# A change to a kernel

A Trainium2 kernel in Tile for eight cores. Each change is traced through the code before it is run; then its result is given, and at the end why.

## The inputs

From the reference program:

~~~python
kernel_name = 'mk_macaron_d1_jaxref_r8_0481f6'
_drawn_inputs = setup_float32
def setup_float32(seed: int=0):
    np.random.seed(seed)
    _w = jnp.asarray
    def _L0_attn_setup():
        import jax, jax.numpy as jnp
        import numpy as np
        key = jax.random.key(0)
        ks = jax.random.split(key, 6)
        B_, S, D, N = (8, 512, 128, 16)
        return {'x': jax.random.normal(ks[0], (B_, S, D), dtype=jnp.float32), 'A': jax.random.normal(ks[1], (N, N), dtype=jnp.float32), 'B': jax.random.normal(ks[2], (D, N), dtype=jnp.float32), 'C': jax.random.normal(ks[3], (N, D), dtype=jnp.float32), 'W_out': jax.random.normal(ks[4], (D, D), dtype=jnp.float32) * 0.02, 'b_out': jax.random.normal(ks[5], (D,), dtype=jnp.float32) * 0.02}
    _L0_attn_in = _L0_attn_setup()
    def _L0_ffn_setup():
        import jax, jax.numpy as jnp
        import numpy as np
        D_IN, D_HID = (128, 512)
        def _ternary(key, shape):
            return jax.random.randint(key, shape, -1, 2).astype(jnp.float32)
        def _tlin(x, w, s):
            return jnp.einsum('bsi,oi->bso', x, w) * s
        key = jax.random.key(0)
        ks = jax.random.split(key, 12)
        inv = lambda fan: 1.0 / np.sqrt(fan).astype(np.float32)
        return {'x': jax.random.normal(ks[0], (4, 256, D_IN), dtype=jnp.float32), 'w1_w': _ternary(ks[1], (D_HID, D_IN)), 'w1_s': jax.random.uniform(ks[2], (D_HID,), dtype=jnp.float32) * inv(D_IN), 'w2_w': _ternary(ks[3], (D_HID, D_IN)), 'w2_s': jax.random.uniform(ks[4], (D_HID,), dtype=jnp.float32) * inv(D_IN), 'h1_w': _ternary(ks[5], (D_HID, D_HID)), 'h1_s': jax.random.uniform(ks[6], (D_HID,), dtype=jnp.float32) * inv(D_HID), 'h2_w': _ternary(ks[7], (D_HID, D_HID)), 'h2_s': jax.random.uniform(ks[8], (D_HID,), dtype=jnp.float32) * inv(D_HID), 'w3_w': _ternary(ks[9], (D_IN, D_HID)), 'w3_s': jax.random.uniform(ks[10], (D_IN,), dtype=jnp.float32) * inv(D_HID)}
    _L0_ffn_in = _L0_ffn_setup()
    _d = {'L0_attn_x': _L0_attn_in['x'], 'L0_attn_A': _L0_attn_in['A'], 'L0_attn_B': _L0_attn_in['B'], 'L0_attn_C': _L0_attn_in['C'], 'L0_attn_W_out': _L0_attn_in['W_out'], 'L0_attn_b_out': _L0_attn_in['b_out'], 'L0_ffn_w1_w': _L0_ffn_in['w1_w'], 'L0_ffn_w1_s': _L0_ffn_in['w1_s'], 'L0_ffn_w2_w': _L0_ffn_in['w2_w'], 'L0_ffn_w2_s': _L0_ffn_in['w2_s'], 'L0_ffn_h1_w': _L0_ffn_in['h1_w'], 'L0_ffn_h1_s': _L0_ffn_in['h1_s'], 'L0_ffn_h2_w': _L0_ffn_in['h2_w'], 'L0_ffn_h2_s': _L0_ffn_in['h2_s'], 'L0_ffn_w3_w': _L0_ffn_in['w3_w'], 'L0_ffn_w3_s': _L0_ffn_in['w3_s']}
    _x0 = _d['L0_attn_x']
    _d['L0_attn_x'] = jax.random.normal(jax.random.fold_in(jax.random.key(0), 1), (8, 512, 128), dtype=_x0.dtype)
    del _x0
    return _d
def setup_float32(seed=0):
    import zlib
    import numpy as np
    out = dict(_drawn_inputs(seed))
    spreads = {}
    factors = {}
    for name, (base, spread) in spreads.items():
        noise = np.random.default_rng([zlib.crc32(name.encode()), seed]).standard_normal(out[name].shape)
        drawn = base * np.exp(spread * noise) if base else spread * noise
        out[name] = jnp.asarray(drawn.astype(out[name].dtype))
    for name, factor in factors.items():
        out[name] = (out[name] * factor).astype(out[name].dtype)
    return out
def setup_inputs():
    return {k: jnp.asarray(v).astype(jnp.bfloat16) for k, v in setup_float32(0).items()}
~~~

## The kernel

This version passes the check below.

~~~python
import concourse.bass as bass
from concourse import mybir
F32 = mybir.dt.float32
BF = mybir.dt.bfloat16
ACT = mybir.ActivationFunctionType
ALU = mybir.AluOpType
D = 128
S = 512
N = 16
L = 32
K = S // L
TR = 4
NT = L // TR
TT = K * TR
EPS = 1e-5
BIAS = 32
class Op:
    def __init__(self, eng, dur, fn, deps=(), prio=0.0, rel=0.0, alloc=None, frees=(), scan=False):
        self.eng, self.dur, self.fn, self.deps = eng, dur, fn, [d for d in deps if d is not None]
        self.prio, self.rel, self.alloc, self.frees, self.scan = prio, rel, alloc, frees, scan
        self.start = None
class Bank:
    def __init__(self, cls):
        self.cls, self.idx, self.users = cls, None, 0
LAT = {"pe": 0.20, "act": 0.175, "dve": 0.145, "pool": 0.08}
def place(ops, banks):
    free = {e: 0.0 for e in LAT}
    pools = {c: [(0.0, b) for b in bs] for c, bs in banks.items()}
    for o in ops:
        o.left = sum(1 for d in o.deps if d.start is None)
        o.kids = []
        for bk in o.frees:
            bk.users += 1
    for o in ops:
        for d in o.deps:
            d.kids.append(o)
    ready = [o for o in ops if o.left == 0]
    done = []
    def at(o):
        t = o.rel
        for d in o.deps:
            lat = 0.0 if (d.eng == o.eng == "pe") else LAT[d.eng]
            t = max(t, d.start + d.dur + lat)
        return t
    for o in ready:
        o.at = at(o)
    while ready:
        guard = {}
        for o in ready:
            if o.scan:
                t = max(o.at, free[o.eng])
                guard[o.eng] = min(guard.get(o.eng, 1e9), t)
                if o.eng == "pe":
                    guard["act"] = min(guard.get("act", 1e9), t + o.dur + LAT["pe"])
                else:
                    guard["pe"] = min(guard.get("pe", 1e9), t + o.dur + LAT["act"])
        best = None
        for o in ready:
            t = max(o.at, free[o.eng])
            if o.alloc is not None:
                p = pools[o.alloc.cls]
                if not p:
                    continue
                t = max(t, min(p)[0])
            g = guard.get(o.eng)
            if not o.scan and g is not None and t < g + 0.064 and t + o.dur > g + 0.005:
                t = g + (0.064 if o.eng == "act" else 0.012)
            key = (t, o.prio)
            if best is None or key < best[0]:
                best = (key, o)
        (t, _), o = best
        o.start = t
        free[o.eng] = t + o.dur
        if o.alloc is not None:
            p = pools[o.alloc.cls]
            m = min(p)
            p.remove(m)
            o.alloc.idx = m[1]
        for bk in o.frees:
            bk.users -= 1
            bk.end = max(getattr(bk, "end", 0.0), t + o.dur + LAT[o.eng])
            if bk.users == 0:
                pools[bk.cls].append((bk.end, bk.idx))
        ready.remove(o)
        done.append(o)
        for k in o.kids:
            k.left -= 1
            if k.left == 0:
                k.at = at(k)
                ready.append(k)
    assert len(done) == len(ops)
    return sorted(done, key=lambda o: o.start)
def input_shard_spec():
    return {"L0_attn_x": (("core_a", "core_b", "hbm"), None, None)}
def kernel(tc, ins, outs):
    nc = tc.nc
    x = ins["L0_attn_x"]
    out = outs[0]
    with tc.sbuf_pool(name="const", bufs=1) as cp, \
         tc.tile_pool(name="dr", bufs=1, space=bass.MemoryType.DRAM) as dp, \
         tc.psum_pool(name="ps", bufs=1) as pp:
        xs = cp.tile([128, NT // 2, D], BF, name="xs")
        xr = x[0].rearrange("(k m j) d -> k m j d", k=K, m=NT // 2)
        def load_x(m, eng):
            eng.dma_start(out=xs[:, m, :], in_=xr[:, m])
        def nat_tile(name, rows_per):
            w = ins[name]
            return cp.tile([128, rows_per, w.shape[1]], BF, name=name + "_n")
        def load_nat(name, eng, rows_per):
            t = nat_tile(name, rows_per)
            eng.dma_start(out=t[:], in_=ins[name][:, :].rearrange("(p b) i -> p b i", b=rows_per))
            return t
        def load_s(name, eng, b):
            s = ins[name]
            t = cp.tile([128, b], BF, name=name + "_n")
            eng.dma_start(out=t[:], in_=s[:].rearrange("(p b) -> p b", b=b))
            return t
        ones = cp.tile([128, 128], BF, name="ones")
        ident = cp.tile([128, 128], BF, name="ident")
        mhalf = cp.tile([128, 8], F32, name="mhalf")
        warm = cp.tile([128, 1], F32, name="warm")
        wrm = cp.tile([128, 512], BF, name="wrm")
        An = cp.tile([128, 128], BF, name="An")
        Cn = cp.tile([128, D], BF, name="Cn")
        Wo = cp.tile([D, D], BF, name="Wo")
        Cp = cp.tile([128, D], BF, name="Cp")
        BT = cp.tile([128, 128], BF, name="BT")
        hsA = cp.tile([128, NT, 2, K, TR], BF, name="hsA")
        hw = cp.tile([128, NT, K, TR], BF, name="hw")
        st0 = cp.tile([128, K + 1], BF, name="st0")
        st1 = cp.tile([128, K + 1], BF, name="st1")
        xnzA = cp.tile([128, NT, D], BF, name="xnzA")
        xnz = [xnzA[:, g, :] for g in range(NT)]
        hqA = cp.tile([128, 2 * NT, 5, TT], BF, name="hqA")
        ET = mybir.EngineType
        with tc.manual_schedule(engines={ET.DVE, ET.Activation, ET.Pool, ET.SP}):
            nc.vector.memset(wrm[:], 1.0)
            nc.gpsimd.memset(ones[:], 1.0)
            nc.vector.memset(mhalf[:], -0.5)
            load_x(0, nc.sync)
            w1s = load_s("L0_ffn_w1_s", nc.scalar, 4)
            w1n = load_nat("L0_ffn_w1_w", nc.sync, 4)
            w2s = load_s("L0_ffn_w2_s", nc.scalar, 4)
            w2n = load_nat("L0_ffn_w2_w", nc.sync, 4)
            nc.gpsimd.affine_select(out=ident[:], in_=ones[:], pattern=[[-1, 128]], base=0, channel_multiplier=1,
                                    compare_op=ALU.is_equal, fill=0.0)
            load_x(1, nc.scalar)
            h1n = load_nat("L0_ffn_h1_w", nc.sync, 4)
            nc.scalar.activation(warm[:], mhalf[:, 0:1], ACT.Gelu)
            h1s = load_s("L0_ffn_h1_s", nc.gpsimd, 4)
            h2s = load_s("L0_ffn_h2_s", nc.gpsimd, 4)
            w3s = load_s("L0_ffn_w3_s", nc.gpsimd, 1)
            h2n = load_nat("L0_ffn_h2_w", nc.sync, 4)
            load_x(2, nc.sync)
            w3n = load_nat("L0_ffn_w3_w", nc.sync, 1)
            load_x(3, nc.sync)
            for t in [An, BT, Cn, Cp, hw, st0, st1, xnzA, hsA]:
                nc.vector.memset(t[:], 0.0)
            hqp = hqA[:].rearrange("p (i h) b t -> p h i b t", h=2)
            for h in range(2):
                nc.vector.memset(hqp[:, h, :, 4 * (1 - h), :], 0.0)
            nc.vector.memset(hsA[BIAS:BIAS + 1], 1.0)
            nc.sync.dma_start(out=BT[:, 0:N], in_=ins["L0_attn_B"][:, :])
            nc.sync.dma_start(out=An[0:N, 0:N], in_=ins["L0_attn_A"][:, :])
            nc.sync.dma_start(out=Cn[0:N, :], in_=ins["L0_attn_C"][:, :])
            nc.sync.dma_start(out=Wo[:], in_=ins["L0_attn_W_out"][:, :])
            nc.sync.dma_start(out=Cp[BIAS:BIAS + 1, :], in_=ins["L0_attn_b_out"][:].rearrange("(o d) -> o d", o=1))
        bank = [pp.tile([128, 512], F32, name=f"bank{i}") for i in range(8)]
        for i in range(9):
            nc.tensor.matmul(bank[7][:], lhsT=wrm[:, 0:128], rhs=wrm[:], start=True, stop=True)
        perm = ident[:].rearrange("p (k h r) -> p h k r", k=K, h=2)
        permc = cp.tile([128, 2, K, TR], BF, name="permc")
        AT = cp.tile([128, 128], BF, name="AT")
        CT = cp.tile([D, 128], BF, name="CT")
        WoT = cp.tile([D, D], BF, name="WoT")
        x1 = cp.tile([128, NT // 2, D], F32, name="x1")
        xnT = cp.tile([D, NT, TT], BF, name="xnT")
        xT1 = cp.tile([D, NT // 2, 2, K, TR], BF, name="xT1")
        xT2 = cp.tile([D, NT, TT], BF, name="xT2")
        x2 = cp.tile([128, NT, D], F32, name="x2")
        WT = {n: cp.tile([128, c, b, 128], BF, name=n + "T")
              for n, c, b in (("w1", 1, 4), ("w2", 1, 4), ("h1", 4, 4), ("h2", 4, 4), ("w3", 4, 1))}
        ops = []
        T0 = 8.8
        def op(eng, dur, fn, deps=(), prio=0.0, rel=0.0, **kw):
            o = Op(eng, dur, fn, deps, prio, max(0.0, rel - T0), **kw)
            ops.append(o)
            return o
        def v(bk, *shape):
            t = bank[bk.idx]
            n = 1
            for d_ in shape:
                n *= d_
            ap = t[:, 0:n]
            if len(shape) == 2:
                return ap.rearrange("p (a b) -> p a b", a=shape[0])
            if len(shape) == 3:
                return ap.rearrange("p (a b c) -> p a b c", a=shape[0], b=shape[1])
            return ap
        MM = 0.027
        idr = 11.3
        def scale(sc, nb, name, rel, prio, extra=1.0):
            scf = cp.tile([128, nb], F32, name=name + "_sf")
            return scf, op("dve", 0.071, lambda: nc.vector.tensor_scalar(scf[:], sc[:], extra, None, ALU.mult),
                           rel=rel, prio=prio)
        def diags(scf, dep, nb, name, eng, prio):
            ds = []
            for b in range(nb):
                d = cp.tile([128, 128], BF, name=f"{name}_d{b}")
                e = nc.vector if eng == "dve" else nc.gpsimd
                ds.append((d, op(eng, 0.163 if eng == "dve" else 0.574,
                                 lambda d=d, b=b: e.tensor_scalar(d[:], ident[:], scf[:, b:b + 1], None, ALU.mult),
                                 [dep], prio, idr)))
            return ds
        def prep(n, nat, ds, cs, cls, act, rel, prio):
            t = WT[n]
            nin, nb = t.shape[1], t.shape[2]
            bk = Bank(cls)
            mm = []
            for i, c in enumerate(cs):
                for b in range(nb):
                    src = nat[:, b, :].rearrange("p (q c) -> p c q", c=nin)[:, c, :]
                    mm.append(op("pe", 0.054,
                                 lambda i=i, b=b, src=src: nc.tensor.matmul(v(bk, len(cs), nb, 128)[:, i, b, :], lhsT=src,
                                                                            rhs=ds[b][0][:], start=True, stop=True),
                                 [ds[b][1]] + mm[-1:], prio, rel, alloc=None if mm else bk))
            dst = t[:, cs[0]:cs[-1] + 1]
            if act:
                return op("act", 0.478, lambda: nc.scalar.copy(out=dst, in_=v(bk, len(cs), nb, 128)), mm, prio, frees=[bk])
            return op("dve", 0.598, lambda: nc.vector.tensor_copy(out=dst, in_=v(bk, len(cs), nb, 128)), mm, prio,
                      frees=[bk])
        def stats(src, sl, deps, prio, name, rel=0.0):
            st = cp.tile([128, 6], F32, name="st_" + name)
            mv = cp.tile([128, 2], F32, name="mv_" + name)
            rs = cp.tile([128, 1], F32, name="rs_" + name)
            o = op("dve", 0.2, lambda: nc.vector.bn_stats(out=st[sl, :], in_=src()), deps, prio, rel)
            o = op("dve", 0.075, lambda: nc.vector.bn_aggr(out=mv[sl, :], in_=st[sl, :]), [o], prio)
            o = op("dve", 0.069, lambda: nc.vector.tensor_scalar(mv[sl, 1:2], mv[sl, 1:2], EPS, None, ALU.add), [o], prio)
            o = op("pool", 0.505, lambda: nc.gpsimd.tensor_tensor(rs[sl, :], mv[sl, 1:2], mhalf[sl, 0:1], ALU.pow), [o],
                   prio)
            return mv, rs, o
        def ln_pair(m, prio, rel):
            mv, rs, o = stats(lambda: xs[:, m, :], slice(0, 128), [], prio, f"p{m}", rel)
            xn = cp.tile([128, D], BF, name=f"xnp{m}")
            bk = Bank("t")
            o = op("dve", 0.223, lambda: nc.vector.tensor_scalar(xn[:], xs[:, m, :], mv[:, 0:1], rs[:], ALU.subtract,
                                                                 ALU.mult), [o], prio)
            o = op("pe", 0.054, lambda: nc.tensor.matmul(v(bk, 2, K, TR), lhsT=xn[:], rhs=perm, start=True, stop=True),
                   [o], prio, idr, alloc=bk)
            return op("act", 0.158, lambda: nc.scalar.copy(out=xT1[:, m], in_=v(bk, 2, K, TR)), [o], prio, frees=[bk])
        def lnT(src, g, dst, deps, prio, name, frees=(), psum=True):
            sl = slice((g % 2) * TT, (g % 2) * TT + TT)
            mv, rs, o = stats(src, sl, deps, prio, name)
            bk = Bank("t")
            n = op("dve", 0.319 if psum else 0.256,
                   lambda: nc.vector.tensor_scalar(xnz[g][sl, :], src(), mv[sl, 0:1], rs[sl, :], ALU.subtract, ALU.mult),
                   [o], prio, frees=frees)
            o = op("pe", MM, lambda: nc.tensor.matmul(v(bk, TT), lhsT=xnz[g], rhs=ident[:, sl], start=True, stop=True),
                   [n], prio, alloc=bk)
            o = op("act", 0.104, lambda: nc.scalar.copy(out=dst, in_=v(bk, TT)), [o], prio, frees=[bk])
            return n, o
        def hidden(wname, wdeps, h, hdep, dst, prio):
            bk = Bank("h")
            mm = []
            for b in range(4):
                for c in range(4):
                    mm.append(op("pe", MM, lambda b=b, c=c: nc.tensor.matmul(
                        v(bk, 4, TT)[:, b, :], lhsT=WT[wname][:, c, b, :], rhs=h[:, c, :], start=(c == 0), stop=(c == 3)),
                        [hdep, wdeps[c]] + mm[-1:], prio, alloc=None if mm else bk))
            return op("act", 0.264, lambda: nc.scalar.activation(dst, v(bk, 4, TT), ACT.Gelu), mm, prio, frees=[bk])
        def ffn(g, i, xT, xdep, prio, res=None):
            ab = Bank("ab")
            mm = []
            for j in (0, 1):
                for b in range(4):
                    mm.append(op("pe", MM, lambda j=j, b=b: nc.tensor.matmul(
                        v(ab, 2, 4, TT)[:, j, b, :], lhsT=WT["w1" if j == 0 else "w2"][:, 0, b, :], rhs=xT,
                        start=True, stop=True), [xdep, (wd1, wd2)[j]] + mm[-1:], prio, alloc=None if mm else ab))
            th = cp.tile([128, 4, TT], F32, name=f"th{i}")
            u = cp.tile([128, 4, TT], F32, name=f"u{i}")
            h = cp.tile([128, 4, TT], BF, name=f"h{i}")
            hg = cp.tile([128, 4, TT], BF, name=f"hg{i}")
            hp = i % 2
            o = op("act", 0.264, lambda: nc.scalar.activation(th[:], v(ab, 2, 4, TT)[:, 0], ACT.Tanh, scale=0.5), mm, prio)
            o = op("dve", 0.335, lambda: nc.vector.scalar_tensor_tensor(u[:], th[:], 1.0, v(ab, 2, 4, TT)[:, 0], ALU.add,
                                                                        ALU.mult), [o], prio)
            o = op("dve", 0.335, lambda: nc.vector.tensor_tensor(h[:], u[:], v(ab, 2, 4, TT)[:, 1], ALU.mult), [o], prio,
                   frees=[ab])
            o = hidden("h1", wdh1, h, o, hg[:], prio)
            t = hqA[:, i]
            o = hidden("h2", wdh2, hg, o, t[:, hp:hp + 4, :], prio)
            z = Bank("z")
            last = None
            if res is not None:
                last = op("pe", 0.054, lambda: nc.tensor.matmul(v(z, D), lhsT=permc[:].rearrange("p h k r -> p (h k r)"),
                                                                rhs=xs[:, res, :], start=True, stop=False),
                          [o, operm], prio, alloc=z)
            for c in range(4):
                last = op("pe", 0.054, lambda c=c: nc.tensor.matmul(
                    v(z, D), lhsT=t[:, c:c + 2, :].rearrange("p a b -> p (a b)"), rhs=WT["w3"][:, c, 0, :],
                    start=(c == 0 and res is None), stop=(c == 3)),
                    [o, wd3] + ([last] if last else []), prio, alloc=None if last else z)
            return z, last
        c1, o1 = scale(w1s, 4, "w1", 12.0, 1)
        c2, o2 = scale(w2s, 4, "w2", 12.2, 2, 0.5)
        wd1 = prep("w1", w1n, diags(c1, o1, 4, "w1", "dve", 2), [0], "ab", True, 12.0, 2)
        lnp = {0: ln_pair(0, 4, 11.2)}
        wd2 = prep("w2", w2n, diags(c2, o2, 4, "w2", "dve", 5), [0], "ab", True, 12.6, 5)
        operm = op("dve", 0.102, lambda: nc.vector.tensor_copy(out=permc[:], in_=perm), [], 60, idr)
        ch1, oh1 = scale(h1s, 4, "h1", 13.2, 10)
        dh1 = diags(ch1, oh1, 4, "h1", "dve", 11)
        ch2, oh2 = scale(h2s, 4, "h2", 13.6, 10)
        dh2 = diags(ch2, oh2, 4, "h2", "pool", 12)
        wdh1 = [prep("h1", h1n, dh1, [c], "h", c % 2 == 0, 14.9, 20) for c in range(4)]
        wdh2 = [prep("h2", h2n, dh2, [c], "z" if c % 2 else "t", c % 2 == 0, 16.5, 30) for c in range(4)]
        cw3, ow3 = scale(w3s, 1, "w3", 15.0, 31, 0.5)
        dw3 = diags(cw3, ow3, 1, "w3", "dve", 32)
        wd3 = prep("w3", w3n, dw3, range(4), "z", True, 17.0, 40)
        order = list(range(1, NT)) + [0]
        def P1(g):
            return 100 + 10 * order.index(g)
        for m in range(1, NT // 2):
            lnp[m] = ln_pair(m, P1(2 * m) - 21, (0, 13.2, 16.7, 17.4)[m])
        bA = Bank("t")
        oA = op("pe", 0.054, lambda: nc.tensor.matmul(v(bA, 128), lhsT=An[:], rhs=ident[:], start=True, stop=True), [], 90,
                17.6, alloc=bA)
        oA = op("dve", 0.198, lambda: nc.vector.tensor_copy(out=AT[:], in_=v(bA, 128)), [oA], 90, frees=[bA])
        nt_done, x1_done = {}, {}
        for g in order:
            m, hp = divmod(g, 2)
            sl = slice(hp * TT, hp * TT + TT)
            z, o = ffn(g, g, xT1[:, m, hp].rearrange("d k r -> d (k r)"), lnp[m], P1(g), m)
            n, nt_done[g] = lnT(lambda z=z, sl=sl: v(z, D)[sl, :], g, xnT[:, g, :], [o], P1(g), f"a{g}", [z])
            x1_done[g] = op("act", 0.158, lambda z=z, sl=sl, m=m: nc.scalar.copy(out=x1[sl, m, :], in_=v(z, D)[sl, :]),
                            [n], P1(g) + 5, frees=[z])
        bC, bW, bP = Bank("t"), Bank("t"), Bank("t")
        oC = op("pe", 0.054, lambda: nc.tensor.matmul(v(bC, 128), lhsT=Cn[:], rhs=ident[:], start=True, stop=True), [], 190,
                18.0, alloc=bC)
        oC = op("dve", 0.198, lambda: nc.vector.tensor_copy(out=CT[:], in_=v(bC, 128)), [oC], 190, frees=[bC])
        oW = op("pe", 0.054, lambda: nc.tensor.matmul(v(bW, 128), lhsT=Wo[:], rhs=ident[:], start=True, stop=True), [], 190,
                18.4, alloc=bW)
        oW = op("dve", 0.198, lambda: nc.vector.tensor_copy(out=WoT[:], in_=v(bW, 128)), [oW], 190, frees=[bW])
        oP = op("pe", 0.054, lambda: nc.tensor.matmul(v(bP, 128), lhsT=CT[:], rhs=WoT[:], start=True, stop=True), [oC, oW],
                190, 18.6, alloc=bP)
        oP = op("dve", 0.198, lambda: nc.vector.tensor_copy(out=Cp[0:N, :], in_=v(bP, 128)[0:N, :]), [oP], 190, frees=[bP])
        def sbank(q):
            return bank[6 + q % 2][:, 0:TT].rearrange("p (k r) -> p k r", k=K)
        seq = [(0, g) for g in range(1, NT)] + [(1, g) for g in range(NT)]
        prev, pdep = st0[:, 0:K], oA
        ends, hs_done = [], {}
        for q, (final, g) in enumerate(seq):
            if q == NT - 1:
                prev = st1[:, 0:K]
            ox = op("pe", MM, lambda q=q, g=g: nc.tensor.matmul(
                sbank(q), lhsT=BT[:], rhs=xnT[:, g, :], start=True, stop=False, skip_group_check=True),
                [nt_done[g]] + ([ends[q - 2]] if q >= 2 else []), 1 + 0.01 * q, 17.4)
            for r in range(TR):
                pdep = op("pe", 0.008, lambda q=q, r=r, prev=prev: nc.tensor.matmul(
                    sbank(q)[:, :, r], lhsT=AT[:], rhs=prev, start=False, stop=True, skip_group_check=True),
                    [ox, pdep], 0, scan=True)
                buf = hsA[:, g, g % 2, :, r] if final else hw[:, g, :, r]
                dst = st1[0:N, 1:K + 1] if q == NT - 2 and r == TR - 1 else buf[0:N]
                pdep = op("act", 0.064, lambda q=q, r=r, dst=dst: nc.scalar.activation(
                    dst, sbank(q)[0:N, :, r], ACT.Tanh), [pdep], 0, scan=True)
                prev = buf
            ends.append(pdep)
            hs_done[g] = pdep
        ybufs = [dp.tile([8, TT, D], BF, name=f"ybuf{i}") for i in range(NT)]
        ys = [cp.tile([128, D], BF, name=f"y{i}") for i in range(NT)]
        ov = out[:, :, :].rearrange("b (k c q) d -> c (b k) (q d)", k=K, c=NT)
        with tc.collective(replica_groups=[list(range(8))], shared_outs=[yb[:] for yb in ybufs], sems=NT) as cc:
            def send(g, sl):
                inc = cc.remote_dma_broadcast_einops(
                    ybufs[g][:], ys[g][sl, :], remote_sem=cc.sems[g], repeat="R p d -> S R p d")
                cc.wait_inc(cc.sems[g], inc, acquire=[ybufs[g][:]])
                nc.sync.dma_start(out=ov[g], in_=ybufs[g][:].rearrange("b (k q) d -> (b k) (q d)", q=TR))
            for g in range(NT):
                m, hp = divmod(g, 2)
                sl = slice(hp * TT, hp * TT + TT)
                pr = 300 + 10 * g
                ba = Bank("t")
                o = op("pe", 0.054, lambda g=g, ba=ba: nc.tensor.matmul(
                    v(ba, D), lhsT=hsA[:, g].rearrange("p h k r -> p (h k r)"), rhs=Cp[:], start=True, stop=True),
                    [hs_done[g], oP], pr, 19.0, alloc=ba)
                ox2 = op("dve", 0.202, lambda g=g, ba=ba, sl=sl, m=m: nc.vector.tensor_tensor(
                    x2[sl, g, :], v(ba, D)[sl, :], x1[sl, m, :], ALU.add), [o, x1_done[g]], pr, frees=[ba])
                n, o = lnT(lambda g=g, sl=sl: x2[sl, g, :], g, xT2[:, g, :], [ox2, nt_done[g]], pr, f"b{g}", psum=False)
                z, o = ffn(g, NT + g, xT2[:, g, :], o, pr)
                o = op("dve", 0.202, lambda g=g, z=z, sl=sl: nc.vector.tensor_tensor(
                    ys[g][sl, :], v(z, D)[sl, :], x2[sl, g, :], ALU.add), [o], pr, frees=[z])
                op("pool", 0.1, lambda g=g, sl=sl: send(g, sl), [o], pr)
            with tc.manual_schedule(engines={ET.DVE, ET.PE, ET.Activation, ET.Pool}):
                for o in place(ops, {"ab": [0, 1], "h": [2, 3], "z": [4], "t": [5]}):
                    o.fn()
~~~

## The check

Each version is built for the chip and then run in the instruction-level simulator with its race detector on. The run must end, and the outputs must be finite and agree with the reference within bounds. A version can fail by a data race, a semaphore race, a deadlock, NaN or inf, wrong values, a read of memory that it has not written, or a refusal by the build. The simulator fills memory that was never written with NaN and refuses most reads of bytes that still belong to an earlier tile. Tile gives a tile its slot at its first write; tiles of one tag take their slots in the order in which the code first writes them, while other ready work may be reordered; a deadlock over slots is found when the kernel is built.

## Change 1, to the kernel above

~~~diff
--- before.py
+++ after.py
@@ -154,12 +154,11 @@
             load_x(2, nc.sync)
             w3n = load_nat("L0_ffn_w3_w", nc.sync, 1)
             load_x(3, nc.sync)
-            for t in [An, BT, Cn, Cp, hw, st0, st1, xnzA, hsA]:
+            for t in [An, BT, Cn, Cp, hw, st0, st1, xnzA]:
                 nc.vector.memset(t[:], 0.0)
             hqp = hqA[:].rearrange("p (i h) b t -> p h i b t", h=2)
             for h in range(2):
                 nc.vector.memset(hqp[:, h, :, 4 * (1 - h), :], 0.0)
-            nc.vector.memset(hsA[BIAS:BIAS + 1], 1.0)
             nc.sync.dma_start(out=BT[:, 0:N], in_=ins["L0_attn_B"][:, :])
             nc.sync.dma_start(out=An[0:N, 0:N], in_=ins["L0_attn_A"][:, :])
             nc.sync.dma_start(out=Cn[0:N, :], in_=ins["L0_attn_C"][:, :])
@@ -229,20 +228,22 @@
                 return op("act", 0.478, lambda: nc.scalar.copy(out=dst, in_=v(bk, len(cs), nb, 128)), mm, prio, frees=[bk])
             return op("dve", 0.598, lambda: nc.vector.tensor_copy(out=dst, in_=v(bk, len(cs), nb, 128)), mm, prio,
                       frees=[bk])
+        ohs = op("pool", 1.0, lambda: nc.gpsimd.tensor_copy(
+            out=hsA[:].rearrange("p g h k r -> p (g h k r)"), in_=ident[:, BIAS:BIAS + 1].to_broadcast([128, NT * 2 * TT])),
+            [], 70, idr)
         def stats(src, sl, deps, prio, name, rel=0.0):
             st = cp.tile([128, 6], F32, name="st_" + name)
             mv = cp.tile([128, 2], F32, name="mv_" + name)
             rs = cp.tile([128, 1], F32, name="rs_" + name)
             o = op("dve", 0.2, lambda: nc.vector.bn_stats(out=st[sl, :], in_=src()), deps, prio, rel)
             o = op("dve", 0.075, lambda: nc.vector.bn_aggr(out=mv[sl, :], in_=st[sl, :]), [o], prio)
-            o = op("dve", 0.069, lambda: nc.vector.tensor_scalar(mv[sl, 1:2], mv[sl, 1:2], EPS, None, ALU.add), [o], prio)
-            o = op("pool", 0.505, lambda: nc.gpsimd.tensor_tensor(rs[sl, :], mv[sl, 1:2], mhalf[sl, 0:1], ALU.pow), [o],
-                   prio)
+            o = op("pool", 0.505, lambda: nc.gpsimd.scalar_tensor_tensor(
+                rs[sl, :], mv[sl, 1:2], EPS, mhalf[sl, 0:1], ALU.add, ALU.pow), [o], prio)
             return mv, rs, o
         def ln_pair(m, prio, rel):
             mv, rs, o = stats(lambda: xs[:, m, :], slice(0, 128), [], prio, f"p{m}", rel)
             xn = cp.tile([128, D], BF, name=f"xnp{m}")
-            bk = Bank("t")
+            bk = Bank("zt")
             o = op("dve", 0.223, lambda: nc.vector.tensor_scalar(xn[:], xs[:, m, :], mv[:, 0:1], rs[:], ALU.subtract,
                                                                  ALU.mult), [o], prio)
             o = op("pe", 0.054, lambda: nc.tensor.matmul(v(bk, 2, K, TR), lhsT=xn[:], rhs=perm, start=True, stop=True),
@@ -251,7 +252,7 @@
         def lnT(src, g, dst, deps, prio, name, frees=(), psum=True):
             sl = slice((g % 2) * TT, (g % 2) * TT + TT)
             mv, rs, o = stats(src, sl, deps, prio, name)
-            bk = Bank("t")
+            bk = Bank("zt")
             n = op("dve", 0.319 if psum else 0.256,
                    lambda: nc.vector.tensor_scalar(xnz[g][sl, :], src(), mv[sl, 0:1], rs[sl, :], ALU.subtract, ALU.mult),
                    [o], prio, frees=frees)
@@ -268,7 +269,8 @@
                         v(bk, 4, TT)[:, b, :], lhsT=WT[wname][:, c, b, :], rhs=h[:, c, :], start=(c == 0), stop=(c == 3)),
                         [hdep, wdeps[c]] + mm[-1:], prio, alloc=None if mm else bk))
             return op("act", 0.264, lambda: nc.scalar.activation(dst, v(bk, 4, TT), ACT.Gelu), mm, prio, frees=[bk])
-        def ffn(g, i, xT, xdep, prio, res=None):
+        def ffn(g, i, xT, xdep, pr, res=None):
+            prio = pr[0]
             ab = Bank("ab")
             mm = []
             for j in (0, 1):
@@ -286,10 +288,13 @@
                                                                         ALU.mult), [o], prio)
             o = op("dve", 0.335, lambda: nc.vector.tensor_tensor(h[:], u[:], v(ab, 2, 4, TT)[:, 1], ALU.mult), [o], prio,
                    frees=[ab])
+            prio = pr[1]
             o = hidden("h1", wdh1, h, o, hg[:], prio)
+            prio = pr[2]
             t = hqA[:, i]
             o = hidden("h2", wdh2, hg, o, t[:, hp:hp + 4, :], prio)
-            z = Bank("z")
+            prio = pr[3]
+            z = Bank("zt")
             last = None
             if res is not None:
                 last = op("pe", 0.054, lambda: nc.tensor.matmul(v(z, D), lhsT=permc[:].rearrange("p h k r -> p (h k r)"),
@@ -312,16 +317,16 @@
         ch2, oh2 = scale(h2s, 4, "h2", 13.6, 10)
         dh2 = diags(ch2, oh2, 4, "h2", "pool", 12)
         wdh1 = [prep("h1", h1n, dh1, [c], "h", c % 2 == 0, 14.9, 20) for c in range(4)]
-        wdh2 = [prep("h2", h2n, dh2, [c], "z" if c % 2 else "t", c % 2 == 0, 16.5, 30) for c in range(4)]
+        wdh2 = [prep("h2", h2n, dh2, [c], "zt", c % 2 == 0, 16.5, 30) for c in range(4)]
         cw3, ow3 = scale(w3s, 1, "w3", 15.0, 31, 0.5)
         dw3 = diags(cw3, ow3, 1, "w3", "dve", 32)
-        wd3 = prep("w3", w3n, dw3, range(4), "z", True, 17.0, 40)
+        wd3 = prep("w3", w3n, dw3, range(4), "zt", True, 17.0, 40)
         order = list(range(1, NT)) + [0]
         def P1(g):
             return 100 + 10 * order.index(g)
         for m in range(1, NT // 2):
             lnp[m] = ln_pair(m, P1(2 * m) - 21, (0, 13.2, 16.7, 17.4)[m])
-        bA = Bank("t")
+        bA = Bank("zt")
         oA = op("pe", 0.054, lambda: nc.tensor.matmul(v(bA, 128), lhsT=An[:], rhs=ident[:], start=True, stop=True), [], 90,
                 17.6, alloc=bA)
         oA = op("dve", 0.198, lambda: nc.vector.tensor_copy(out=AT[:], in_=v(bA, 128)), [oA], 90, frees=[bA])
@@ -329,11 +334,17 @@
         for g in order:
             m, hp = divmod(g, 2)
             sl = slice(hp * TT, hp * TT + TT)
-            z, o = ffn(g, g, xT1[:, m, hp].rearrange("d k r -> d (k r)"), lnp[m], P1(g), m)
-            n, nt_done[g] = lnT(lambda z=z, sl=sl: v(z, D)[sl, :], g, xnT[:, g, :], [o], P1(g), f"a{g}", [z])
-            x1_done[g] = op("act", 0.158, lambda z=z, sl=sl, m=m: nc.scalar.copy(out=x1[sl, m, :], in_=v(z, D)[sl, :]),
-                            [n], P1(g) + 5, frees=[z])
-        bC, bW, bP = Bank("t"), Bank("t"), Bank("t")
+            z, o = ffn(g, g, xT1[:, m, hp].rearrange("d k r -> d (k r)"), lnp[m], (15, 25, 35, 45) if g == order[0] else [P1(g)] * 4, m)
+            if g == order[0]:
+                n, nt_done[g] = lnT(lambda z=z, sl=sl: v(z, D)[sl, :], g, xnT[:, g, :], [o], 46, f"a{g}", [z])
+                x1_done[g] = op("act", 0.158, lambda z=z, sl=sl, m=m: nc.scalar.copy(out=x1[sl, m, :], in_=v(z, D)[sl, :]),
+                                [n], 120, frees=[z])
+            else:
+                x1_done[g] = o = op("act", 0.158, lambda z=z, sl=sl, m=m: nc.scalar.copy(out=x1[sl, m, :],
+                                                                                        in_=v(z, D)[sl, :]),
+                                    [o], P1(g), frees=[z])
+                n, nt_done[g] = lnT(lambda sl=sl, m=m: x1[sl, m, :], g, xnT[:, g, :], [o], P1(g), f"a{g}", psum=False)
+        bC, bW, bP = Bank("zt"), Bank("zt"), Bank("zt")
         oC = op("pe", 0.054, lambda: nc.tensor.matmul(v(bC, 128), lhsT=Cn[:], rhs=ident[:], start=True, stop=True), [], 190,
                 18.0, alloc=bC)
         oC = op("dve", 0.198, lambda: nc.vector.tensor_copy(out=CT[:], in_=v(bC, 128)), [oC], 190, frees=[bC])
@@ -357,7 +368,7 @@
             for r in range(TR):
                 pdep = op("pe", 0.008, lambda q=q, r=r, prev=prev: nc.tensor.matmul(
                     sbank(q)[:, :, r], lhsT=AT[:], rhs=prev, start=False, stop=True, skip_group_check=True),
-                    [ox, pdep], 0, scan=True)
+                    [ox, pdep, ohs], 0, scan=True)
                 buf = hsA[:, g, g % 2, :, r] if final else hw[:, g, :, r]
                 dst = st1[0:N, 1:K + 1] if q == NT - 2 and r == TR - 1 else buf[0:N]
                 pdep = op("act", 0.064, lambda q=q, r=r, dst=dst: nc.scalar.activation(
@@ -378,17 +389,17 @@
                 m, hp = divmod(g, 2)
                 sl = slice(hp * TT, hp * TT + TT)
                 pr = 300 + 10 * g
-                ba = Bank("t")
+                ba = Bank("zt")
                 o = op("pe", 0.054, lambda g=g, ba=ba: nc.tensor.matmul(
                     v(ba, D), lhsT=hsA[:, g].rearrange("p h k r -> p (h k r)"), rhs=Cp[:], start=True, stop=True),
                     [hs_done[g], oP], pr, 19.0, alloc=ba)
                 ox2 = op("dve", 0.202, lambda g=g, ba=ba, sl=sl, m=m: nc.vector.tensor_tensor(
                     x2[sl, g, :], v(ba, D)[sl, :], x1[sl, m, :], ALU.add), [o, x1_done[g]], pr, frees=[ba])
                 n, o = lnT(lambda g=g, sl=sl: x2[sl, g, :], g, xT2[:, g, :], [ox2, nt_done[g]], pr, f"b{g}", psum=False)
-                z, o = ffn(g, NT + g, xT2[:, g, :], o, pr)
+                z, o = ffn(g, NT + g, xT2[:, g, :], o, [pr] * 4)
                 o = op("dve", 0.202, lambda g=g, z=z, sl=sl: nc.vector.tensor_tensor(
                     ys[g][sl, :], v(z, D)[sl, :], x2[sl, g, :], ALU.add), [o], pr, frees=[z])
                 op("pool", 0.1, lambda g=g, sl=sl: send(g, sl), [o], pr)
             with tc.manual_schedule(engines={ET.DVE, ET.PE, ET.Activation, ET.Pool}):
-                for o in place(ops, {"ab": [0, 1], "h": [2, 3], "z": [4], "t": [5]}):
+                for o in place(ops, {"ab": [0, 1], "h": [2, 3], "zt": [4, 5]}):
                     o.fn()
~~~

### Trace

1. The diff in order.
   - Start-up: `hsA` leaves the memset list, and its `BIAS` row memset goes.
   - `ohs`: a Pool copy of a broadcast `ident` column into all of `hsA`.
   - `stats`: the DVE add of `EPS` and the Pool pow become one Pool `scalar_tensor_tensor`.
   - `ln_pair`, `lnT`, `ffn`, `prep`, and the A, C, W, P and `ba` products: bank classes "z" and "t" merge into "zt".
   - `ffn`: takes four priorities.
   - First-pass loop: for seven groups the norm reads `x1` in SBUF instead of the PSUM bank.
   - Scan: each matmul also depends on `ohs`.
   - `place`: "zt" owns banks 4 and 5.

2. Contents of `hsA`. The removed lines made every row 0 and row 32 equal to 1. The new source is `ident[:, BIAS:BIAS + 1]`, column 32 of an identity matrix: partition 32 holds 1 and the other 127 hold 0. The values match.
   - Size: K = 512/32 = 16, TT = 16*4 = 64, NT = 8. The broadcast has 8*2*64 = 1024 columns, and `hsA` per partition is 8*2*16*4 = 1024.
   - Both operands are bf16 in SBUF, the step-0 free dimension is on the source only, and partitions start at 0. The Trainium skill's GPSIMD page lists `tensor_copy` among Pool's operations, and no PSUM is involved.

3. Could `hsA` be overwritten by `ohs` after scan results are stored, or be read unwritten?
   - `ohs` depends on no placed op. Its source `ident` is written earlier by the traced Pool `affine_select`.
   - Every scan matmul lists `[ox, pdep, ohs]`, so `place` gives it a start at least 1.0 + 0.08 after that of `ohs`. Emission is sorted by start, so `ohs` is traced first.
   - First trip, q=0: the destination is `hw`, still zeroed by memset. At q=6, r=3 it is `st1`, also still zeroed. At q=7, the first final trip, the ACT write goes to `hsA[0:16, 0, 0, :, 0]`. At q=14 it goes to group 7, half 1.
   - Tile orders each such write after `ohs` by its access history, and orders the PE reads of the whole `hsA[:, g]` likewise. The unused half and rows 16 to 127 come from `ohs`. This closes.

4. Does row 32 of 1 disturb the recurrence when `prev = buf` comes from `hsA`? `AT` is the transpose of `An`, zero outside 16 by 16, so its contraction row 32 is zero. The product adds 0*1. In the attention read, that row meets `Cp[32]`, the bias. Both are as intended.

5. New `stats`. `scalar_tensor_tensor(rs, mv[1:2], EPS, mhalf, ALU.add, ALU.pow)` computes (var + 1e-5)^(-0.5), the old two steps combined.
   - Argument order matches the DVE call `(u, th, 1.0, ab, add, mult)`.
   - All operands are fp32 [P,1] in SBUF with the same start partition, 0 or 64. `mhalf` is memset to -0.5 over 128 rows. Pool already executes `pow` through `tensor_tensor`.
   - Whether Pool accepts this fused form is not stated by the Trainium skill. No printed line forbids it, so some doubt remains.
   - `mv[:, 1:2]` is no longer modified. Its other reader takes only `mv[:, 0:1]`, so the mean is untouched.

6. The norm input moved to `x1`. For g=1 (`order[0]`) the old form stays: `bn_stats` reads z, `n` frees it, then the ACT copy, dependent on `n`, frees it too, so `users` is 2.
   - For g=2: ACT copies `v(z, D)[0:64]` into `x1[0:64, 1, :]`, then `stats` and the subtract read `x1[0:64, 1, :]` with deps `[o]`, where `o` is that copy. The writer precedes the reader, under the same slice.
   - For g=7: partitions 64:128, m=3. For g=0, the last: partitions 0:64, m=0, while g=1 used 64:128 of m=0; these are disjoint.
   - `frees` is empty for `lnT` there, and the copy alone frees z, so `users` is 1. After the copy nobody reads z.
   - `x1` is fp32, so no precision is lost. `x1_done[g]` is still set for all eight groups and is consumed by `ox2`.

7. Closures in `ffn`. `prio` is rebound three times, but `op` takes its value at call time, and no lambda uses it. The tuple has four entries, indices 0 to 3; `[P1(g)] * 4` and `[pr] * 4` also have four. The caller's integer `pr` is separate from the parameter.

8. Could two "zt" banks be held by chains that each need a third?
   - Holders and how they release: `ln_pair`, `lnT`, A, C, W and P wait only for one copy. `prep` waits for diagonals and a copy, and diagonals need no bank. `ba` waits for `x1_done[g]`, which is finished before the final scan can reach g, or for g=1 follows `n` without a new bank.
   - Another holder is the residual z: its first matmul allocates on `[o, operm]`, but its next matmuls need `wd3`, which itself needs a "zt" bank.
   - To block, two z banks must be taken before `wd3` takes one. The first z needs all four `wdh2` and then g=1's h1, Gelu, h2, Gelu. The second needs g=2, priority 110.
   - `wd3`'s first matmul is ready at 17.0 - 8.8 = 8.2 once `dw3` is done (DVE priority 32), with priority 40 against 45 for z. The four `wdh2` blocks (release 16.5) precede g=1's h2, and its 16 matmuls plus a Gelu come before z. So one z at most holds a bank, and the other remains for `wd3`. The exact placement is not computed here, but two residual z before `wd3` is far from it.

9. PSUM reuse. `place` returns a bank at the last user's end plus latency, and the allocating op starts no earlier, so emission order puts each reader before the next writer. Two bank objects never share an index while live. Accumulations in "zt" are single-bank groups: each z starts with `start=True` on its first matmul, and a later one in that bank comes only after the earlier is drained. The Trainium skill's PSUM page says a first matmul clears the bits over the whole bank's written quadrants; with one live group per bank nothing is lost. The scan banks 6 and 7 stay separate.

10. Removed waits. The DVE memsets of `hsA` carried no explicit semaphore, and Tile makes all waits. Pool's order gains `ohs` beside diagonals, pow ops and sends; none of `ohs`'s inputs comes from a later Pool op, so the in-order queue has no cycle. SBUF does not grow.

11. Weighing. The riskiest new access is `hsA` filled by Pool while the scan later overwrites parts; `[ox, pdep, ohs]` with the column-32 broadcast closes it. The remaining doubts are the fused Pool instruction's acceptance and the merged pool's placement, neither of which shows a fault in the printed lines. The forecast is that the version passes.

Verdict before the run: it passes the check (chance of passing: 82 in 100).

### Result

The version was refused by the build.

~~~text
ValueError: I-375: Engine Pool is invalid for TensorScalarPtr instruction. Must be DVE. A scalar_tensor_tensor runs only on the Vector engine (DVE), and the compiler refuses the program. Use nc.vector.scalar_tensor_tensor
~~~

## Trying a fix

The message refuses a TensorScalarPtr instruction on engine Pool and names `scalar_tensor_tensor`, which only DVE runs. The one such call on Pool is in `stats`: `nc.gpsimd.scalar_tensor_tensor(` computes (variance + `EPS`) to the power in `mhalf`. The change set the fault off by folding the former DVE add and Pool pow into it; step 5 left its acceptance in doubt. The other `scalar_tensor_tensor`, in `ffn`, is already on `nc.vector`. A repair can add `EPS` before the pow with instructions that Pool accepts. Moving the add to DVE would put that work back on the engine that the change relieves. Two Pool instructions keep it off: a `tensor_scalar` add, a form already used by the "pool" `diags`, then the original `tensor_tensor` pow.

~~~diff
--- before.py
+++ after.py
@@ -238,6 +238,7 @@
             o = op("dve", 0.2, lambda: nc.vector.bn_stats(out=st[sl, :], in_=src()), deps, prio, rel)
             o = op("dve", 0.075, lambda: nc.vector.bn_aggr(out=mv[sl, :], in_=st[sl, :]), [o], prio)
-            o = op("pool", 0.505, lambda: nc.gpsimd.scalar_tensor_tensor(
-                rs[sl, :], mv[sl, 1:2], EPS, mhalf[sl, 0:1], ALU.add, ALU.pow), [o], prio)
+            o = op("pool", 0.1, lambda: nc.gpsimd.tensor_scalar(mv[sl, 1:2], mv[sl, 1:2], EPS, None, ALU.add), [o], prio)
+            o = op("pool", 0.505, lambda: nc.gpsimd.tensor_tensor(rs[sl, :], mv[sl, 1:2], mhalf[sl, 0:1], ALU.pow), [o],
+                   prio)
             return mv, rs, o
         def ln_pair(m, prio, rel):
~~~

The refused instruction is gone, and its arithmetic returns in two steps on the same partitions. The pow depends on the add, and Tile supplies the wait for the rewritten `mv` column; the mean column stays as it was. No tile or bank is added. The new risks are the immediate scalar on Pool, where the printed Pool call takes a pointer, and a shifted placement. A fault behind the refusal, in the `ohs` broadcast or class "zt", is still possible but less likely. Chance of passing: 85 in 100.

The patched version passed the check.

The run confirms that no refused instruction remains and that the placement holds with the extra Pool op; the patched version was not run on a chip. It cures the fault for the check and gives up only the fusion into one instruction. The sentence that calls the `tensor_scalar` add "a form already used" by the "pool" `diags` is false: that call is a `tensor_scalar`, but it multiplies by a pointer scalar. Another mend is the old split of `stats`, with the add on `nc.vector`; it would put that instruction back on DVE.

## Why change 1 failed

The rule that decides the case comes from the build's message: a `scalar_tensor_tensor` is accepted on the Vector engine only, whatever its operands and ALU operations. The lines before the change were protected because the work was split: `nc.vector.tensor_scalar` added `EPS`, and Pool ran only a `tensor_tensor` with `ALU.pow`. The fused form stood 20 times in the list of ops (4 + 8 + 8), and one is enough.

On a chip. The build refuses this version, so no program exists and nothing reaches a chip.

The trace in hindsight. Step 5 went wrong. It set the new Pool line beside "the DVE call `(u, th, 1.0, ab, add, mult)`", checked argument order, dtype and partitions, and wrote "No printed line forbids it". A call that is legal on DVE, and `pow` inside a Pool `tensor_tensor`, were taken as support for a different instruction on Pool. The printed passing code gave a hint, not a proof: its only `scalar_tensor_tensor` is on `nc.vector`, and `stats` spends a separate DVE instruction before the Pool pow. No line printed before the run states the engine rule, so a rule of the build had to be known.

Step 11 repeated the error: it named the `hsA` fill the riskiest new access and forecast a pass, while one of the two doubts that it kept was the fault. The bank argument of step 8 was left uncomputed. The patched version keeps the "zt" pool and passes, though with one more Pool op in each call of `stats`.

To carry over. When a change fuses two instructions and issues the result on another engine, check that exact instruction against that engine: a `scalar_tensor_tensor` is accepted on DVE only, even where Pool accepts `tensor_tensor` with the same ALU operation.
